# A change to a kernel

A Trainium2 kernel in raw Bass. Each change is traced through the code before it is run; then its result is given, and at the end why.

## The inputs

From the reference program:

~~~python
kernel_name = 'mk_perceiver_d2_seqx_r4_6875f8'
~~~

The reference program's inputs, by name, type and shape:

~~~text
x: float32 [2, 256, 256]
ctx_1024: float32 [2, 4096, 256]
L0_xattn_Wq: float32 [256, 512]
L0_xattn_Wk: float32 [256, 512]
L0_xattn_Wv: float32 [256, 512]
L0_xattn_Wo: float32 [512, 256]
L0_xattn_bo: float32 [256]
L0_attn_wq: float32 [256, 256]
L0_attn_wk: float32 [256, 256]
L0_attn_wv: float32 [256, 256]
L0_attn_wgq: float32 [256, 128]
L0_attn_wgk: float32 [256, 128]
L0_attn_wgv: float32 [256, 128]
L0_attn_r_out_w: float32 [128, 256]
L0_attn_gate_local_w: float32 [16, 16]
L0_attn_gate_remote_w: float32 [16, 16]
L0_attn_w_out: float32 [256, 256]
L0_ffn_gate_w: float32 [256, 8]
L0_ffn_w1: float32 [8, 256, 1024]
L0_ffn_b1: float32 [8, 1024]
L0_ffn_w2: float32 [8, 1024, 256]
L0_ffn_b2: float32 [8, 256]
L1_xattn_wq: float32 [256, 256]
L1_xattn_bq: float32 [256]
L1_xattn_wk: float32 [256, 256]
L1_xattn_bk: float32 [256]
L1_xattn_wv: float32 [256, 256]
L1_xattn_bv: float32 [256]
L1_xattn_wo: float32 [256, 256]
L1_xattn_bo: float32 [256]
L1_attn_w: float32 [256]
L1_attn_u: float32 [256]
L1_attn_mix_k: float32 [256]
L1_attn_mix_v: float32 [256]
L1_attn_mix_r: float32 [256]
L1_attn_Wk: float32 [256, 256]
L1_attn_Wv: float32 [256, 256]
L1_attn_Wr: float32 [256, 256]
L1_attn_Wo: float32 [256, 256]
L1_ffn_Wr: float32 [8, 256]
L1_ffn_W1: float32 [8, 256, 1024]
L1_ffn_W2: float32 [8, 1024, 256]
~~~

## The kernel

This version passes the check below. Parts that the changes do not touch are left out, as marked.

~~~python
import numpy as np
import concourse.bass as bass
from concourse import mybir
from contextlib import ExitStack
F32 = mybir.dt.float32
F32R = mybir.dt.float32r
U32 = mybir.dt.uint32
ALU = mybir.AluOpType
ACT = mybir.ActivationFunctionType
AX = mybir.AxisListType
B, S, D = 2, 256, 256
TOK = B * S
TT = TOK // 128
# ... lines 14 to 16 left out
KT = CHUNK // 128
# ... lines 18 to 36 left out
def perceiver(nc, ins, out, upto=6):
    ctx = ExitStack()
    with ctx:
# ... lines 40 to 50 left out
        x = sb("x", [128, TT, D])
# ... lines 52 to 62 left out
        c_in = sb("c_in", [128, KT, D])
# ... lines 64 to 72 left out
        bias = sb("bias", [128, 16])
        row = sb("row", [1, 256])
        bank = [ctx.enter_context(nc.psum_tensor(f"bank{i}", [128, 512], F32)) for i in (0, 1)]
# ... lines 76 to 84 left out
        CA = {c.layer: phase(f"ca{c.layer}", "w w0 whl qp q wo wop op res bias" + (" wT wTc pad clear" if c.layer else "")) for c in (X0, X1)}
# ... lines 86 to 90 left out
            def n(self, key, count):
                return count + self.base[key]
        POOL_HEADS, DVE_HEADS = (0, 1, 2, 4, 6, 7), (3, 5)
        def summed(i, h):
            key, mine = ("acc", POOL_HEADS) if h in POOL_HEADS else ("accd", DVE_HEADS)
            return key, (i * len(mine) + mine.index(h) + 1) * KT
        def max_counts(c, b):
            return dict(qh=c.heads, qhh=2 * c.groups, ql=c.heads, ctx=16 * NCH, tr=2 * NCH, ch=2 * NCH, cl=2 * NCH,
                        kp=c.tiles * NCH, kev=c.tiles * NCH, s=c.heads * NCH, red=c.heads * NCH,
                        m=1, mt=1, mr=1, md=16 if c.layer == 0 else 128)
        def att_counts(c, b):
            own = (dict(z=1, acc=len(POOL_HEADS) * KT * NCH, accd=len(DVE_HEADS) * KT * NCH, osb=0) if c.layer == 0
                   else dict(z=1 - b, acc=0, accd=0, osb=2))
            return dict(ctx=16 * NCH, tr=2 * NCH, ch=2 * NCH, cl=2 * NCH, vp=KT * NCH, v=KT * NCH, khi=c.groups * NCH,
# ... lines 105 to 107 left out
        signals = dict(qh="dve", qhh="act", ql="dve", ctx="sp", tr="pe", ch="act", cl="dve", kp="pe", kev="act", s="pe",
                       red="dve", m="dve", mt="pe", mr="act", md="act", z="pool", vp="pe", v="dve", khi="dve", kl="dve", kone="act",
                       p="act", pfree="pe", acc="pool", accd="dve", d="pe", rd="dve", o="dve", osb="act")
        def once(name, looped, rest=""):
            sems = {k: sem(f"{name}_{k}") for k in (*looped, *rest.split())}
            for k, e in looped.items():
                ahead[e].append(sems[k])
            return Phase(sems, {k: int(k in looped) for k in sems})
# ... lines 116 to 118 left out
        def runs(name, counts):
# ... lines 120 to 122 left out
            for c in (X0, X1):
                for b in range(B):
                    credit = {"s": c.hpt} if name == "max" else {"s": c.ups, **(dict(
                        acc=len(POOL_HEADS) * KT, accd=len(DVE_HEADS) * KT) if c.layer == 0 else {})}
# ... lines 127 to 130 left out
        ln_counts = dict(var=1, std=1, xn=TT, tr=1, xT=2)
# ... lines 132 to 172 left out
        la_GV = arena[:, 6976:7248].rearrange("p (b h d) -> p b h d", b=B, h=NHG)
        la_q = arena[:, 7248:9296].rearrange("p (h q) -> p h q", h=NHL)
        la_gq = arena[:, 9296:10320].rearrange("p (h q) -> p h q", h=NHG)
        la_S = arena[:, 10320:14416].rearrange("p (h k) -> p h k", h=NHL)
        la_PT = arena[:, 14416:18512]
        la_mask = arena[:, 18512:18768]
        la_lmask = arena[:, 18768:18896].rearrange("p (u n) -> p u n", u=2)
        la_m = arena[:, 18896:18920]
        la_r = arena[:, 18920:18944]
        la_rs = arena[:, 18944:18960]
        la_cb, la_cT = arena[:, 18992:19248], arena[:, 19248:19504]
        la_rq, la_rqT = arena[:, 19504:19632], arena[:, 19632:19760]
        la_xp = arena[:, 19760:20272].rearrange("p (f b c n) -> p f b c n", f=2, b=B, c=2)
        la_xs = qT[:, 0, 0:256].rearrange("p (f n) -> p f n", f=2)
        la_LS = P[:, 2, 0:512].rearrange("p (h n) -> p h n", h=NHG)
        la_LPT = P[:, 2, 512:1024]
        la_G = P[:, 3, 0:64].rearrange("p (f h) -> p f h", f=2)
        la_gcol = bias[:, 0:4].rearrange("p (f w) -> p f w", f=2)
        la_keys = [1 if t % 2 == 0 else 2 for t in range(TT)]
        la_bufs = [NHL * k * 128 // 1024 for k in la_keys]
        la_quads = [NHL * k // 4 + 1 for k in la_keys]
        def upto_t(counts, t):
            return sum(counts[:t])
        E, F = 8, 1024
        FM = F // 128
        gm = {k: sem("gm_" + k) for k in "w lp t ex cT cTc b2 done bt btc".split()}
        em = once("em", dict(w="sp", w1h="act", w1l="dve", w2h="act", w2l="dve", h="pe", g="act", hh="dve", hl="dve", y="pe", acc="dve"))
        cm = once("cm", dict(w="sp", w2="sp", h="pe", g="act", y="pe", yc="dve"), "lp t ex c pw pm pmc tr trc s res iota wr")
        gate_w = arena[:, 0:16].rearrange("p (f e) -> p f e", f=2)
        lg = arena[:, 16:48].rearrange("p (t e) -> p t e", t=TT)
        top8 = arena[:, 48:80].rearrange("p (t e) -> p t e", t=TT)
        idx8 = arena[:, 80:112].bitcast(U32).rearrange("p (t e) -> p t e", t=TT)
        idxf = arena[:, 112:144].rearrange("p (t e) -> p t e", t=TT)
        tw = arena[:, 144:152].rearrange("p (k t) -> p k t", k=2)
        comb = arena[:, 152:184].rearrange("p (t e) -> p t e", t=TT)
        ohtmp = arena[:, 184:248].rearrange("p (k t e) -> p k t e", k=2, t=TT)
        rank_e = arena[:, 248:280].rearrange("p (t e) -> p t e", t=TT)
        rank = arena[:, 280:288].rearrange("p (k t) -> p k t", k=2)
        tot = arena[:, 288:296]
        incl = arena[:, 296:304]
        combT = arena[0:8, 512:1024]
        b2sb = arena[0:8, 1024:1280]
        b1n = arena[0:64, 1280:1408]
        b1T = arena[:, 1408:1472]
        wr_nat = arena[0:8, 1472:1728]
        w1raw = arena[:, 2048:4096].rearrange("p (f n) -> p f n", f=2)
        w2raw = arena[:, 4096:6144].rearrange("p (k n) -> p k n", k=FM)
        h32 = arena[:, 6144:10240].rearrange("p (m t) -> p m t", m=FM)
        w1_hi, w1_lo = (w_split[:, 2 * n:2 * n + 2, :] for n in range(2))
        w2_hi, w2_lo = (q_lm[:, 8 * n:8 * n + 8, :] for n in range(2))
        h_hi = q_hi[:].rearrange("p h q -> p (h q)").rearrange("p (m t) -> p m t", m=FM)
        h_lo = q_hh[:].rearrange("p h q -> p (h q)").rearrange("p (m t) -> p m t", m=FM)
        rw = {k: sem("rw_" + k) for k in "w v we tr trc mx pj ev sr a a2 o out res".split()}
# ... lines 226 to 233 left out
        rw_vec = bias[:, 0:10].rearrange("p (n f) -> p n f", n=5)
        rw_wexp = bias[:, 10:12]
# ... lines 236 to 238 left out
        cw2 = arena[:, 4096:6144].rearrange("p (k n) -> p k n", k=FM)
        PA = arena[:, 6144:10240].rearrange("p (t s) -> p t s", t=TT)
        PW = arena[:, 10240:14336].rearrange("p (t s) -> p t s", t=TT)
        PWT = arena[:, 14336:18432].rearrange("p (e t) -> p e t", e=E)
        Ptmp = arena[:, 18432:20480].rearrange("p (n s) -> p n s", n=2)
        permT = qT[:, :, :].rearrange("p a t -> p (a t)").rearrange("p (f s) -> p f s", f=2)
        hT = c_in[:, :, :].rearrange("p a t -> p (a t)").rearrange("p (m s) -> p m s", m=FM)
        yS = V[:, :, :].rearrange("p a t -> p (a t)").rearrange("p (e d) -> p e d", e=E)
        iota_s = P[:, 2, :]
        before = P[:, 3, 0:128]
        @program.sync
        def _(sp):
            signal_ahead(sp, "sp")
            sp.dma_start(x[:], ins["x"].rearrange("b (u p) d -> p (b u) d", p=128)).then_inc(x_in, 16)
            def cross(c, stage):
                a = CA[c.layer]
                if c.layer == 0:
                    for n, w in enumerate(("Wq", "Wk", "Wv")):
                        sp.dma_start(w_raw[:, n], ins[f"L0_xattn_{w}"].rearrange("(f p) n -> p f n", p=128)).then_inc(a["w"], 16)
                    sp.dma_start(row[0:1, 0:D], ins["L0_xattn_bo"].rearrange("(a n) -> a n", a=1)).then_inc(a["bias"], 16)
                else:
                    sp.wait_ge(stage_done, BLOCK_ENGINES * stage)
                    for n, w in enumerate(("wq", "wk", "wv")):
                        sp.dma_start(w_nat[:, n], ins[f"L1_xattn_{w}"].rearrange("(o p) n -> p o n", p=128)).then_inc(a["w"], 16)
                    sp.dma_start(wo_nat, ins["L1_xattn_wo"].rearrange("(o p) n -> p o n", p=128)).then_inc(a["w"], 16)
                    sp.dma_start(row[0:1, 0:D], ins["L1_xattn_bo"].rearrange("(a n) -> a n", a=1)).then_inc(a["bias"], 16)
                    for n, w in enumerate(("bq", "bk")):
                        for f in range(2):
                            sp.dma_start(bias[:, 2 * n + f:2 * n + f + 1],
                                         ins[f"L1_xattn_{w}"][128 * f:128 * f + 128].rearrange("(p a) -> p a", a=1)).then_inc(a["bias"], 16)
                    sp.wait_ge(a["pad"], 1)
                    for g in range(4):
                        for j in range(4):
                            h = 4 * g + j
                            sp.dma_start(bias[32 * j:32 * j + 16, 4 + g:5 + g],
                                         ins["L1_xattn_bv"][16 * h:16 * h + 16].rearrange("(p a) -> p a", a=1)).then_inc(a["bias"], 16)
                for b in range(B):
                    chunks = ins["ctx_1024"][b].rearrange("(c k p) d -> c p k d", k=KT, p=128)
                    m, t = MAXP[c.layer, b], ATT[c.layer, b]
                    for ph in (m, t):
# ... lines 279 to 284 left out
                        with sp.Fori(0, NCH) as i:
                            sp.wait_ge(ph["tr"], ph.n("tr", 2 * i))
                            sp.dma_start(c_in[:], chunks[bass.ds(i, 1), :, :, :].rearrange("a p k d -> p (a k) d")).then_inc(ph["ctx"], 16)
                    if b == 1 and c.layer == 0:
                        sp.wait_ge(MAXP[0, 1]["ql"], MAXP[0, 1].n("ql", c.heads))
                        sp.dma_start(wout, ins["L0_xattn_Wo"].rearrange("(k p) n -> p k n", p=128)).then_inc(a["wo"], 16)
            def stage_free(n):
                sp.wait_ge(stage_done, BLOCK_ENGINES * n)
            def local_attention():
                stage_free(1)
                for n, w in enumerate(("wq", "wk", "wv")):
                    sp.dma_start(la_wqkv[:, n], ins[f"L0_attn_{w}"].rearrange("(f p) n -> p f n", p=128)).then_inc(la["w"], 16)
                for n, w in enumerate(("wgq", "wgk", "wgv")):
                    sp.dma_start(la_wg[:, n], ins[f"L0_attn_{w}"].rearrange("(f p) n -> p f n", p=128)).then_inc(la["w"], 16)
                sp.dma_start(la_rout, ins["L0_attn_r_out_w"]).then_inc(la["w"], 16)
                sp.dma_start(la_wout, ins["L0_attn_w_out"].rearrange("(f p) n -> p f n", p=128)).then_inc(la["w"], 16)
                for n, w in enumerate(("gate_local_w", "gate_remote_w")):
                    for f in range(2):
                        sp.dma_start(la_gcol[:, f, n:n + 1],
                                     ins[f"L0_attn_{w}"][8 * f:8 * f + 8, :].rearrange("h (d a) -> (h d) a", a=1)).then_inc(la["w"], 16)
            def dense_mixture():
                stage_free(2)
                sp.dma_start(gate_w, ins["L0_ffn_gate_w"].rearrange("(f p) e -> p f e", p=128)).then_inc(gm["w"], 16)
                sp.dma_start(b2sb, ins["L0_ffn_b2"]).then_inc(gm["w"], 16)
                sp.dma_start(b1n, ins["L0_ffn_b1"].rearrange("e (m p) -> (e m) p", p=128)).then_inc(gm["w"], 16)
                w1d = ins["L0_ffn_w1"].rearrange("e (f p) n -> e p f n", p=128)
                w2d = ins["L0_ffn_w2"].rearrange("e (k p) n -> e p k n", p=128)
                with sp.Fori(0, E) as e:
                    sp.wait_ge(em["w1l"], em.n("w1l", e))
                    sp.dma_start(w1raw, w1d[bass.ds(e, 1)].rearrange("a p f n -> p (a f) n")).then_inc(em["w"], 16)
                    sp.wait_ge(em["w2l"], em.n("w2l", e))
                    sp.dma_start(w2raw, w2d[bass.ds(e, 1)].rearrange("a p k n -> p (a k) n")).then_inc(em["w"], 16)
            def rwkv():
                stage_free(4)
                for n, w in enumerate(("Wk", "Wv", "Wr", "Wo")):
                    sp.dma_start(rw_nat[:, n], ins[f"L1_attn_{w}"].rearrange("(o p) n -> p o n", p=128)).then_inc(rw["w"], 16)
                for n, w in enumerate(("w", "u", "mix_k", "mix_v", "mix_r")):
                    for f in range(2):
                        sp.dma_start(rw_vec[:, n, f:f + 1], ins[f"L1_attn_{w}"][128 * f:128 * f + 128].rearrange("(p a) -> p a", a=1)).then_inc(rw["v"], 16)
            def chunk_mixture():
                stage_free(5)
                sp.dma_start(wr_nat, ins["L1_ffn_Wr"]).then_inc(cm["wr"], 16)
                w1d = ins["L1_ffn_W1"].rearrange("e (f p) n -> e p f n", p=128)
                w2d = ins["L1_ffn_W2"].rearrange("e (k p) n -> e p k n", p=128)
                with sp.Fori(0, E) as e:
                    sp.wait_ge(cm["h"], cm.n("h", FM * e))
                    sp.dma_start(cw1, w1d[bass.ds(e, 1)].rearrange("a p f n -> p (a f) n")).then_inc(cm["w"], 16)
                    sp.wait_ge(cm["y"], cm.n("y", e))
                    sp.dma_start(cw2, w2d[bass.ds(e, 1)].rearrange("a p k n -> p (a k) n")).then_inc(cm["w2"], 16)
            cross(X0, 0)
            if upto >= 2: local_attention()
            if upto >= 3: dense_mixture()
            if upto >= 4: cross(X1, 3)
            if upto >= 5: rwkv()
            if upto >= 6: chunk_mixture()
            sp.wait_ge(stage_done, BLOCK_ENGINES * upto)
            sp.dma_start(out.rearrange("b (u p) d -> p (b u) d", p=128), x[:]).then_inc(out_stored, 16)
            sp.wait_ge(out_stored, 16)
        @program.gpsimd
        def _(pool):
# ... lines 345 to 372 left out
            def cross(c, stage):
                for b in range(B):
                    t = ATT[c.layer, b]
                    if c.layer == 0:
                        if b == 1:
                            pool.wait_ge(ATT[0, 0]["d"], ATT[0, 0].n("d", 1))
                        pool.sem_inc(t["acc"], len(POOL_HEADS) * KT)
# ... lines 380 to 393 left out
                    with pool.Fori(0, NCH) as i:
                        for u in POOL_HEADS:
                            pool.wait_ge(t["p"], t.n("p", i * 8 + u + 1))
                            for k in range(KT):
                                pool.wait_ge(t["acc"], t.n("acc", summed(i, u)[1] - KT + k))
                                pool.tensor_tensor(acc_p[:, u, :], acc_p[:, u, :],
                                                   P[:, u % 4, k * S:(k + 1) * S], ALU.add).then_inc(t["acc"], 1)
# ... lines 401 to 437 left out
        def _(act):
# ... lines 439 to 443 left out
            def layer_norm(n):
# ... lines 445 to 448 left out
                act.activation(xnT[:, 0, :], bank[0][:], ACT.Copy).then_inc(ln["xT"], 1)
            def context_high(c, ph, f, i, dst):
                act.wait_ge(ph["tr"], ph.n("tr", 2 * i + f + 1))
                act.activation(c_hi[:, f, :], dst[:], ACT.Copy).then_inc(ph["ch"], 1)
            def cross(c, stage):
                a = CA[c.layer]
                if c.layer == 0:
                    act.wait_ge(a["w"], 48)
                    srcs = [w_raw[:, 1], w_raw[:, 2]]
                    for n, (src, hi) in enumerate(zip(srcs, (wk_hi, wv_hi))):
                        act.activation(hi, src, ACT.Copy).then_inc(a["w0"], 1)
                else:
                    for n in range(3):
                        act.wait_ge(a["wT"], n + 1)
                        pt = bank[n % 2]
                        if n == 0:
                            act.activation(w_raw[:, 0, 0, :], pt[:], ACT.Copy).then_inc(a["wTc"], 1)
                        else:
                            hi = (wk_hi, wv_hi)[n - 1]
                            act.activation(hi[:, :, 0:256], pt[:].rearrange("p (f n) -> p f n", f=2), ACT.Copy).then_inc(a["w0"], 1)
                for b in range(B):
                    m, t = MAXP[c.layer, b], ATT[c.layer, b]
                    for h0 in range(0, c.heads, c.hpg):
# ... lines 472 to 478 left out
                        for dst in (slice(0, 64), slice(64, 128)) if c.layer == 0 else (block(g, 0), block(g, 2)):
                            act.activation(q_hh[dst, h0:h0 + c.hpg, :],
                                           q_hi[r:r + c.rows, h0:h0 + c.hpg, :].bitcast(F32), ACT.Copy).then_inc(m["qhh"], 1)
# ... lines 482 to 487 left out
                    def keep(i, tiles):
                        for n in tiles:
# ... lines 490 to 492 left out
                            dst = Kst[c.layer][:, n, bass.ts(i, CHUNK)]
                            if c.layer == 0:
                                act.activation(dst, src, ACT.Copy)
                                act.activation(k_max[n % 2][:], src, ACT.Copy).then_inc(m["kev"], 1)
                            else:
                                act.activation(dst, src, ACT.Identity, bias=bias[:, 2 + n:3 + n])
                                act.activation(k_max[n % 2][:], src, ACT.Identity, bias=bias[:, 2 + n:3 + n]).then_inc(m["kev"], 1)
# ... lines 500 to 506 left out
                    with act.Fori(0, NCH - 1) as i:
# ... lines 508 to 510 left out
                    act.activation(shift[0:2 * c.heads, :], bank[0][0:2 * c.heads, 0:128], ACT.Copy).then_inc(m["mr"], 1)
# ... lines 512 to 520 left out
                    def keys(i, g):
                        tile, r = hidden_of(c, g)
                        act.activation(k_h1[g % 2][0:64, :], Kst[0][r:r + 64, tile, bass.ts(i, CHUNK)], ACT.Copy).then_inc(t["kone"], 1)
# ... lines 524 to 544 left out
                        keys(0, 1)
                    with act.Fori(0, NCH - 1) as i:
                        chunk(i)
                    chunk(NCH - 1, last=True)
                    if c.layer == 1:
                        act.wait_ge(t["pfree"], t.n("pfree", NCH * c.units + 4))
                        for k in range(2):
                            act.activation(P[:, 0, 512 * k:512 * k + 512], bank[k][:], ACT.Copy).then_inc(t["osb"], 1)
            def local_attention():
                act.wait_ge(la["gt"], 2)
                act.activation(la_gate, bank[2][:, 0:128].rearrange("p (t h) -> p t h", t=TT), ACT.Sigmoid).then_inc(la["g"], 1)
                for t in range(TT):
                    keys, quads = 128 * la_keys[t], upto_t(la_quads, t)
                    act.wait_ge(la["m"], 2 * t + 2)
                    for h in range(NHL):
                        last = act.activation(la_S[:, h, 0:keys], la_S[:, h, 0:keys], ACT.Exp, bias=la_m[:, h:h + 1])
                    for h in range(NHG):
                        last = act.activation(la_LS[:, h, :], la_LS[:, h, :], ACT.Exp, bias=la_m[:, NHL + h:NHL + h + 1])
                    last.then_inc(la["e"], 1)
                    for n in range(1, la_quads[t], 2):
                        act.wait_ge(la["tr"], quads + n + 1)
                        dst = la_LPT if n == la_quads[t] - 1 else la_PT[:, 512 * n:512 * n + 512]
                        act.activation(dst, bank[2 + n % 2][:], ACT.Copy).then_inc(la["pta"], 1)
# ... lines 568 to 583 stand in the diff
                act.wait_ge(rw["pj"], 6)
                for m in range(2):
                    act.activation(rw_sr[:, m].rearrange("p b t -> p (b t)"), bank[2 + m][:], ACT.Sigmoid).then_inc(rw["sr"], 1)
                act.wait_ge(rw["a"], 1)
                act.activation(rw_A[:], rw_A[:], ACT.Exp)
                act.activation(rw_Bc[:], rw_Bc[:], ACT.Exp)
                act.activation(rw_A2[:], rw_A2[:], ACT.Exp)
                act.activation(rw_B2[:], rw_B2[:], ACT.Exp).then_inc(rw["a2"], 1)
            def chunk_mixture():
                act.wait_ge(cm["t"], cm.n("t", 1))
                act.activation(tw[:, 1, :], tw[:, 0, :], ACT.Exp).then_inc(cm["ex"], 1)
                with act.Fori(0, E) as e:
# ... lines 596 to 602 stand in the diff
            cross(X0, 0)
            stage_end(act, 1)
            if upto >= 2:
                layer_norm(1)
                local_attention()
                stage_end(act, 2)
            if upto >= 3:
                layer_norm(2)
                dense_mixture()
                stage_end(act, 3)
            if upto >= 4:
                layer_norm(3)
                cross(X1, 3)
                stage_end(act, 4)
            if upto >= 5:
                layer_norm(4)
                rwkv()
                stage_end(act, 5)
            if upto >= 6:
                layer_norm(5)
                chunk_mixture()
                stage_end(act, 6)
        @program.tensor
        def _(pe):
            mm = nc.tensor.matmul
# ... lines 628 to 640 left out
            def three(dst, pairs):
                for n, (l, r) in enumerate(pairs):
                    last = mm(dst, l, r, start=(n == 0), stop=(n == len(pairs) - 1))
                return last
            def cross(c, stage):
# ... lines 646 to 661 left out
                for n in range(c.tiles):
                    if n >= 2:
                        pe.wait_ge(a["q"], n - 1)
                    for f in range(2):
                        last = mm(bank[2 + n % 2][:], wq[:, f, 128 * n:128 * n + 128], xnT[:, f, :], start=(f == 0), stop=(f == 1))
# ... lines 667 to 674 left out
                for b in range(B):
# ... lines 676 to 689 left out
                    def project(i, n):
# ... lines 691 to 696 left out
                        cols = slice(128 * n, 128 * n + 128)
                        pairs = [(w[:, f, cols], v[:, f, :]) for f in range(2)
                                 for w, v in ((wk_hi, c_hi), (wk_hi, c_lo), (wk_lo, c_hi))]
                        three(bank[2 + n % 2][:], pairs).then_inc(m["kp"], 1)
                    def maxima(i, n, heads):
                        pe.wait_ge(m["kev"], m.n("kev", c.tiles * i + n + 1))
                        for j in heads:
# ... lines 704 to 708 left out
                            for qt in range(2):
                                last = mm(score[h % 2][:, 512 * qt:512 * qt + 512], q_hi[:, h, 128 * qt:128 * qt + 128],
# ... lines 711 to 725 left out
                    with pe.Fori(0, NCH - 1) as i:
# ... lines 727 to 737 left out
                    for k in range(2):
                        for n in range(4):
                            mm(bank[k][:, 128 * n:128 * n + 128], zeros[:], zeros[:], start=(n == 0), stop=False, skip_group_check=True)
# ... lines 741 to 745 left out
                    def weigh(i, u):
                        if c.layer == 0:
# ... lines 748 to 750 left out
                            for k in range(KT):
                                for j in range(2):
                                    p = u // 2
                                    last = mm(bank[p // 2][64 * j:64 * j + 64, S * (p % 2):S * (p % 2) + S],
# ... lines 755 to 757 left out
                        else:
# ... lines 759 to 761 left out
                            for j in range(4):
                                last = mm(bank[g // 2][32 * j:32 * j + 32, S * (g % 2):S * (g % 2) + S],
# ... lines 764 to 766 left out
                    def chunk(i, first=False, last=False):
                        def values(k):
# ... lines 769 to 771 left out
                            cols = slice(128 * k, 128 * k + 128)
                            pairs = [(v[:, f, cols], w[:, f, 0:c.hid]) for f in range(2)
                                     for v, w in ((c_hi, wv_hi), (c_hi, wv_lo), (c_lo, wv_hi))]
                            three(bank[3][:, 0:c.hid], pairs).then_inc(t["vp"], 1)
                        def scores(u):
# ... lines 777 to 787 left out
                            if c.layer == 0:
                                hl, h1 = k_hl[g % 2], k_h1[g % 2]
                                for k in range(KT):
                                    o = score[u % 2][:, S * k:S * k + S]
                                    cols = slice(128 * k, 128 * k + 128)
                                    mm(o, hl[:, cols], q_hh[:, g, :], start=True, stop=False)
                                    last = mm(o, h1[0:65, cols], q_lm[0:65, g, :], start=False, stop=True)
                            else:
                                cols = slice(128 * (u % KT), 128 * (u % KT) + 128)
                                for j in range(0, 4, 2):
                                    h = 4 * g + j
                                    o = score[u % 2][:, S * j:S * j + 2 * S]
                                    last = mm(o, k_st[h // 2 % 4][:, cols], q_hh[:, h:h + 2, :], start=True, stop=True)
# ... lines 801 to 820 left out
                    with pe.Fori(1, NCH - 1) as i:
# ... lines 822 to 826 left out
                    if c.layer == 0:
# ... lines 828 to 830 left out
                        for h in range(8):
                            p, j = h // 2, h % 2
                            last = mm(score[0][64 * j:64 * j + 64, S * p:S * p + S], ones[:, 0:64], acc_p[:, h, :],
                                      start=True, stop=True, tile_position=(0, 64 * j))
                        last.then_inc(t["d"], 1)
                    else:
                        pe.wait_ge(t["osb"], t.n("osb", 2))
                        for k in range(2):
                            last = mm(score[0][:, 512 * k:512 * k + 512], den_pick[:], P[:, 0, 512 * k:512 * k + 512], start=True, stop=True)
# ... lines 840 to 842 left out
                pe.wait_ge(a["bias"], 16 if c.layer == 0 else 16 * 21)
                pe.wait_ge(ATT[c.layer, 1]["o"], ATT[c.layer, 1].n("o", 4))
                for n in range(TT):
                    if n >= 2:
                        pe.wait_ge(a["res"], n - 1)
                    for k in range(4):
                        mm(bank[2 + n % 2][:, 0:D], oT[:, k, 128 * n:128 * n + 128], wout[:, k, :], start=(k == 0), stop=False)
                    mm(bank[2 + n % 2][:, 0:D], ones[0:1, :], row[0:1, 0:D], start=False, stop=True).then_inc(a["op"], 1)
            def local_attention():
                pe.wait_ge(la["w"], 192)
                step = [0]
                def project(pairs, out=None):
# ... lines 855 to 859 left out
                    for k, (l, r) in enumerate(pairs):
                        last = mm(bank[2 + n % 2][:, 0:width], l, r, start=(k == 0), stop=(k == len(pairs) - 1))
# ... lines 862 to 877 left out
                for t in range(TT):
                    for f in range(2):
                        last = mm(bank[2][:, 32 * t:32 * t + 32], la_QT[:, f, 128 * t:128 * t + 128], la_G[:, f, :],
# ... lines 881 to 884 left out
                for t in range(TT):
# ... lines 886 to 888 left out
                    for n in range(la_bufs[t]):
                        if bufs >= 2:
                            pe.wait_ge(la["sb"], bufs - 1)
                        for h in range(hpb):
                            hh = n * hpb + h
                            last = mm(score[bufs % 2][:, keys * h:keys * h + keys], la_q[:, hh, :],
                                      la_KT[:, hh // 8, b * S:b * S + keys], start=True, stop=True)
# ... lines 896 to 899 left out
                    for h in range(NHG):
                        last = mm(bank[1][:, LAT * h:LAT * h + LAT], la_gq[:, h, :], la_GKT[:, b * LAT:b * LAT + LAT], start=True, stop=True)
# ... lines 902 to 918 left out
                    for h in range(NHL):
                        for k in range(nk):
                            blk = h * nk + k
                            mm(bank[0][:, 17 * h:17 * h + 17], la_PT[:, 128 * blk:128 * blk + 128], la_V[:, 2 * b + k, h, :],
                               start=(k == 0), stop=(k == nk - 1))
                    for h in range(0, NHG, 2):
                        last = mm(bank[0][:, 272 + 17 * h:306 + 17 * h], la_LPT[:, 64 * h:64 * h + 128],
# ... lines 926 to 930 left out
                    mm(bank[1][:, 256:512], la_rqT, la_rout, start=True, stop=True).then_inc(la["rem"], 1)
# ... lines 932 to 936 left out
                    for f in range(2):
                        last = mm(bank[1][:, 256:512], la_cT[:, 128 * f:128 * f + 128], la_wout[:, f, :], start=(f == 0), stop=(f == 1))
                    last.then_inc(la["out"], 1)
            def logits(g, n, w):
                pe.wait_ge(LN[n]["xT"], LN[n].n("xT", 2))
                for t in range(TT):
                    for f in range(2):
                        last = mm(bank[2][:, E * t:E * t + E], xnT[:, f, 128 * t:128 * t + 128], w[:, f, :], start=(f == 0), stop=(f == 1))
                last.then_inc(g["lp"], 1)
            def dense_mixture():
                pe.wait_ge(gm["w"], 48)
                logits(gm, 2, gate_w)
                nc.tensor.transpose(bank[3][:, 0:64], b1n, ident[0:64, 0:64]).then_inc(gm["bt"], 1)
                pe.wait_ge(gm["cT"], 1)
                for t in range(TT):
                    last = nc.tensor.transpose(bank[2][0:8, 128 * t:128 * t + 128], comb[:, t, :], ident[:])
                last.then_inc(gm["cTc"], 1)
                pe.wait_ge(gm["b2"], 1)
                for t in range(TT):
                    last = mm(score[0][:, D * t:D * t + D], combT[:, 128 * t:128 * t + 128], b2sb, start=True, stop=True)
                last.then_inc(gm["done"], 1)
                pe.wait_ge(gm["done"], 2)
                with pe.Fori(0, E) as e:
                    pe.wait_ge(em["w1l"], em.n("w1l", e + 1))
                    for m in range(FM):
                        if m < 2:
                            pe.wait_ge(em["g"], em.n("g", FM * e))
                        else:
                            pe.wait_ge(em["g"], em.n("g", FM * e + m - 1))
# ... lines 966 to 972 stand in the diff
                            pe.wait_ge(em["acc"], em.n("acc", TT * e))
# ... lines 974 to 981 stand in the diff
                for n in range(4):
                    if n >= 2:
                        pe.wait_ge(rw["trc"], n - 1)
                    for f in range(2):
                        for o in range(2):
                            last = nc.tensor.transpose(bank[n % 2][:, 256 * f + 128 * o:256 * f + 128 * o + 128],
                                                       rw_nat[:, n, o, 128 * f:128 * f + 128], ident[:])
                    last.then_inc(rw["tr"], 1)
                pe.wait_ge(rw["trc"], 4)
                for n, (w, src) in enumerate(((0, rw_xk), (1, rw_xv), (2, rw_xr))):
                    pe.wait_ge(rw["mx"], n + 1)
                    for m in range(2):
                        dst = (score[0][:, 512 * m:512 * m + 512], score[1][:, 512 * m:512 * m + 512], bank[2 + m][:])[n]
                        for f in range(2):
                            last = mm(dst, rw_W[:, w, f, 128 * m:128 * m + 128], src[:, f].rearrange("p b t -> p (b t)"),
                                      start=(f == 0), stop=(f == 1))
                        last.then_inc(rw["pj"], 1)
                pe.wait_ge(rw["o"], 1)
                for t in range(TT):
                    if t >= 2:
                        pe.wait_ge(rw["res"], t - 1)
                    b, u = t // 2, t % 2
                    for f in range(2):
                        last = mm(bank[t % 2][:, 0:D], rw_out[:, f, b, 128 * u:128 * u + 128], rw_W[:, 3, f, :], start=(f == 0), stop=(f == 1))
                    last.then_inc(rw["out"], 1)
            def chunk_mixture():
# ... lines 1008 to 1016 left out
                for t in range(TT):
                    for k in range(t + 1):
                        mm(bank[3][:, 8 * t:8 * t + 8], ones[:] if k < t else before, comb[:, k, :], start=(k == 0), stop=(k == t))
                for k in range(TT):
                    last = mm(bank[3][:, 32:40], ones[:], comb[:, k, :], start=(k == 0), stop=(k == TT - 1))
                last.then_inc(cm["c"], 1)
                pe.wait_ge(cm["pw"], cm.n("pw", TT))
                for n in range(4):
                    f, half = n // 2, n % 2
                    for t in range(TT):
                        last = mm(score[n // 2][:, 512 * half:512 * half + 512], xn[:, t, 128 * f:128 * f + 128],
                                  PA[:, t, 512 * half:512 * half + 512], start=(t == 0), stop=(t == TT - 1))
                    last.then_inc(cm["pm"], 1)
                for e in range(E):
# ... lines 1031 to 1034 left out
                pe.wait_ge(cm["trc"], cm.n("trc", 1 + E))
                pe.wait_ge(cm["pmc"], cm.n("pmc", 4))
                with pe.Fori(0, E) as e:
                    pe.wait_ge(cm["w"], cm.n("w", 16 * e + 16))
                    for m in range(FM):
                        if m < 2:
                            pe.wait_ge(cm["g"], cm.n("g", FM * e))
                        else:
                            pe.wait_ge(cm["g"], cm.n("g", FM * e + m - 1))
                        for f in range(2):
                            last = mm(bank[m % 2][:, 0:128], cw1[:, f, 128 * m:128 * m + 128], permT[:, f, bass.ts(e, 128)],
                                      start=(f == 0), stop=(f == 1))
                        last.then_inc(cm["h"], 1)
                    pe.wait_ge(cm["g"], cm.n("g", FM * e + FM))
                    pe.wait_ge(cm["w2"], cm.n("w2", 16 * e + 16))
                    pe.wait_ge(cm["yc"], cm.n("yc", e))
                    for k in range(FM):
                        last = mm(bank[2][:, 0:D], hT[:, k, :], cw2[:, k, :], start=(k == 0), stop=(k == FM - 1))
                    last.then_inc(cm["y"], 1)
                pe.wait_ge(cm["yc"], cm.n("yc", E))
                for t in range(TT):
                    if t >= 2:
                        pe.wait_ge(cm["res"], cm.n("res", t - 1))
                    for e in range(E):
                        last = mm(bank[t % 2][:, 0:D], PWT[:, e, 128 * t:128 * t + 128], yS[:, e, :], start=(e == 0), stop=(e == E - 1))
# ... lines 1060 to 1086 left out
        def _(dve):
# ... lines 1088 to 1093 left out
            def layer_norm(n):
# ... lines 1095 to 1104 left out
                for t in range(TT):
                    v.tensor_scalar(xn[:, t, :], x[:, t, :], mv[:, t, 0:1], rstd[:, t:t + 1], ALU.subtract, ALU.mult).then_inc(ln["xn"], 1)
# ... lines 1107 to 1109 left out
            def context_low(ph, f, i, src):
                dve.wait_ge(ph["ch"], ph.n("ch", 2 * i + f + 1))
                v.tensor_tensor(c_lo[:, f, :], src[:], c_hi[:, f, :].bitcast(F32), ALU.subtract).then_inc(ph["cl"], 1)
            def cross(c, stage):
                a = CA[c.layer]
                if c.layer == 0:
                    for n, (hi, lo) in enumerate(((wk_hi, wk_lo), (wv_hi, wv_lo))):
                        dve.wait_ge(a["w0"], n + 1)
                        v.tensor_tensor(lo, w_raw[:, n + 1], hi.bitcast(F32), ALU.subtract).then_inc(a["whl"], 1)
                else:
                    link(v.memset(bias[:, 4:8], 0.0))
# ... lines 1121 to 1127 left out
                    for n, (hi, lo) in enumerate(((wk_hi, wk_lo), (wv_hi, wv_lo))):
                        dve.wait_ge(a["w0"], n + 1)
                        v.tensor_tensor(lo[:, :, 0:256], bank[(n + 1) % 2][:].rearrange("p (f n) -> p f n", f=2),
                                        hi[:, :, 0:256].bitcast(F32), ALU.subtract).then_inc(a["whl"], 1)
                    dve.wait_ge(a["bias"], 16 * 21)
                for n in range(c.tiles):
# ... lines 1134 to 1136 left out
                    else:
                        v.tensor_scalar(qT[:, 2 + n, :], bank[2 + n % 2][:], bias[:, n:n + 1], c.scale, ALU.add, ALU.mult).then_inc(a["q"], 1)
# ... lines 1139 to 1144 left out
                for b in range(B):
# ... lines 1146 to 1153 left out
                    for h in range(c.heads):
# ... lines 1155 to 1157 left out
                        v.scalar_tensor_tensor(out=q_lm[0:64, h, :] if c.layer == 0 else q_hh[block(g, 1), h, :],
                                               in0=qT[rows, qt0 + h // c.hpt, toks],
                                               scalar=mask[rows, h % c.hpt:h % c.hpt + 1], in1=q_hi[rows, h, :].bitcast(F32),
                                               op0=ALU.mult, op1=ALU.subtract).then_inc(m["ql"], 1)
                    def reduce(i, heads):
                        for h in heads:
                            dve.wait_ge(m["s"], m.n("s", i * c.heads + h + 1))
                            v.tensor_reduce(mx[:, bass.ds(i, 1), 2 * h:2 * h + 2], score[h % 2][:].rearrange("p (q k) -> p q k", q=2),
# ... lines 1166 to 1171 left out
                    with dve.Fori(0, NCH - 1) as i:
# ... lines 1173 to 1181 left out
                    def split(i, g):
                        n = i * c.groups + g
                        tile, r = hidden_of(c, g)
                        src = Kst[c.layer][r:r + c.rows, tile, bass.ts(i, CHUNK)]
# ... lines 1186 to 1194 left out
                        v.tensor_tensor(rest, src, high.bitcast(F32), ALU.subtract).then_inc(t["kl"], 1)
# ... lines 1196 to 1237 left out
                    with dve.Fori(0, NCH - 1) as i:
# ... lines 1239 to 1248 left out
                    else:
                        v.reciprocal(P[:, 1, :], score[0][:]).then_inc(t["rd"], 1)
                        dve.wait_ge(t["rd"], t.n("rd", 1))
                        for k in range(4):
                            link(v.tensor_tensor(oT[:, k, toks], bank[k // 2][:, S * (k % 2):S * (k % 2) + S], P[:, 1, S * k:S * k + S],
                                                 ALU.mult))
                            v.tensor_scalar(oT[:, k, toks], oT[:, k, toks], bias[:, 4 + k:5 + k], None, ALU.add).then_inc(t["o"], 1)
                for n in range(TT):
                    dve.wait_ge(a["op"], n + 1)
                    v.tensor_tensor(x[:, n, :], bank[2 + n % 2][:, 0:D], x[:, n, :], ALU.add).then_inc(a["res"], 1)
            def local_attention():
# ... lines 1260 to 1274 left out
                for n, (dst, width) in enumerate(dsts):
# ... lines 1276 to 1332 left out
            def top_two(g):
                dve.wait_ge(g["lp"], 1)
                link(v.tensor_copy(lg, bank[2][:, 0:E * TT].rearrange("p (t e) -> p t e", t=TT)))
# ... lines 1336 to 1340 left out
                link(last)
                link(v.tensor_copy(idxf, idx8))
                v.tensor_tensor(tw[:, 0, :], top8[:, :, 1], top8[:, :, 0], ALU.subtract).then_inc(g["t"], 1)
                dve.wait_ge(g["ex"], 1)
                link(v.tensor_scalar(tw[:, 0, :], tw[:, 1, :], 1.0, None, ALU.add))
                link(v.reciprocal(tw[:, 0, :], tw[:, 0, :]))
                link(v.tensor_tensor(tw[:, 1, :], tw[:, 0, :], tw[:, 1, :], ALU.mult))
            def dense_mixture():
                dve.wait_ge(gm["bt"], 1)
                v.tensor_copy(b1T, bank[3][:, 0:64]).then_inc(gm["btc"], 1)
                for f in range(2):
                    last = v.tensor_copy(c_hi[:, f, :], xnT[:, f, :])
                link(last)
                last = v.tensor_tensor(c_lo[:], xnT, c_hi[:].bitcast(F32), ALU.subtract)
                link(last)
                top_two(gm)
                for t in range(TT):
                    for k in range(2):
                        last = v.tensor_scalar(ohtmp[:, k, t, :], iota8[:], idxf[:, t, k:k + 1], tw[:, k, t:t + 1], ALU.is_equal, ALU.mult)
                link(last)
                v.tensor_tensor(comb, ohtmp[:, 0], ohtmp[:, 1], ALU.add).then_inc(gm["cT"], 1)
                dve.wait_ge(gm["cTc"], 1)
                v.tensor_copy(combT, bank[2][0:8, :]).then_inc(gm["b2"], 1)
# ... lines 1364 to 1385 stand in the diff
                    dve.wait_ge(rw["tr"], n + 1)
                    v.tensor_copy(rw_W[:, n], bank[n % 2][:].rearrange("p (f n) -> p f n", f=2)).then_inc(rw["trc"], 1)
                xt = xnT.rearrange("p f (b t) -> p f b t", b=B)
                v.memset(rw_xp[:, :, :, 0:1], 0.0)
                for f in range(2):
                    last = v.tensor_copy(rw_xp[:, f, :, 1:S], xt[:, f, :, 0:S - 1])
                link(last)
                link(v.tensor_tensor(full(rw_d), xnT.rearrange("p f t -> p (f t)"), full(rw_xp), ALU.subtract))
                dve.wait_ge(rw["v"], 160)
                for n, dst in enumerate((rw_xk, rw_xv, rw_xr)):
                    for f in range(2):
                        last = v.scalar_tensor_tensor(out=dst[:, f], in0=rw_d[:, f], scalar=rw_vec[:, 2 + n, f:f + 1],
                                                      in1=rw_xp[:, f], op0=ALU.mult, op1=ALU.add)
                    last.then_inc(rw["mx"], 1)
                dve.wait_ge(rw["we"], 1)
                link(v.tensor_scalar(rw_wexp, rw_wexp, -1.0, None, ALU.mult))
                v.memset(rw_o[:, :, :, 0:1], NEG)
                v.memset(rw_p[:, :, :, 0:1], 0.0)
                link(v.memset(rw_q[:, :, :, 0:1], 0.0))
                dve.wait_ge(rw["pj"], 4)
                v.tensor_copy(full(rw_k), score[0][:])
                link(v.tensor_copy(full(rw_v), score[1][:]))
                for m in range(2):
# ... lines 1409 to 1418 left out
                for m in range(2):
                    v.tensor_tensor(rw_A[:, m], rw_o[:, m, :, 0:S], rw_no[:, m], ALU.subtract)
                    v.tensor_tensor(rw_Bc[:, m], rw_Bc[:, m], rw_no[:, m], ALU.subtract)
                    v.scalar_tensor_tensor(out=rw_A2[:, m], in0=rw_o[:, m, :, 0:S], scalar=rw_wexp[:, m:m + 1],
                                           in1=rw_o[:, m, :, 1:S + 1], op0=ALU.add, op1=ALU.subtract)
                    last = v.tensor_tensor(rw_B2[:, m], rw_k[:, m], rw_o[:, m, :, 1:S + 1], ALU.subtract)
# ... lines 1425 to 1443 left out
                for t in range(TT):
                    dve.wait_ge(rw["out"], t + 1)
                    v.tensor_tensor(x[:, t, :], bank[t % 2][:, 0:D], x[:, t, :], ALU.add).then_inc(rw["res"], 1)
            def chunk_mixture():
# ... lines 1448 to 1458 left out
                link(v.tensor_tensor(incl, incl, tot, ALU.subtract))
# ... lines 1460 to 1477 left out
                for e in range(E):
                    dve.wait_ge(cm["tr"], cm.n("tr", e + 2))
                    v.tensor_copy(PWT[:, e, :], bank[2 + e % 2][:]).then_inc(cm["trc"], 1)
                with dve.Fori(0, E) as e:
                    dve.wait_ge(cm["y"], cm.n("y", e + 1))
                    v.tensor_copy(yS[:, bass.ds(e, 1), :].rearrange("p a d -> p (a d)"), bank[2][:, 0:D]).then_inc(cm["yc"], 1)
                for t in range(TT):
                    dve.wait_ge(cm["s"], cm.n("s", t + 1))
                    v.tensor_tensor(x[:, t, :], bank[t % 2][:, 0:D], x[:, t, :], ALU.add).then_inc(cm["res"], 1)
# ... lines 1487 to 1518 left out
def kernel(**inputs):
# ... lines 1520 to 1527 left out
    out = nc.dram_tensor("out_x", (B, S, D), F32, kind="ExternalOutput").ap()
# ... lines 1529 to 1531 left out
~~~

## The check

Each version is built for the chip and then run in the instruction-level simulator with its race detector on. The run must end, and the outputs must be finite and agree with the reference within bounds. A version can fail by a data race, a semaphore race, a deadlock, NaN or inf, wrong values, a read of memory that it has not written, or a refusal by the build. The simulator fills memory that was never written with NaN and refuses most reads of bytes that still belong to an earlier tile.

## Change 1, to the kernel above

~~~diff
--- before.py
+++ after.py
@@ -568,16 +568,25 @@
             def dense_mixture():
                 act.wait_ge(gm["t"], 1)
                 act.activation(tw[:, 1, :], tw[:, 0, :], ACT.Exp).then_inc(gm["ex"], 1)
-                with act.Fori(0, E) as e:
-                    act.wait_ge(em["w"], em.n("w", 32 * e + 32))
+                def high_w1(e):
+                    act.wait_ge(em["w"], em.n("w", 32 * e + 16))
                     act.wait_ge(em["h"], em.n("h", FM * e))
                     act.activation(w1_hi, w1raw, ACT.Copy).then_inc(em["w1h"], 1)
-                    act.wait_ge(em["y"], em.n("y", TT * e))
-                    act.activation(w2_hi, w2raw, ACT.Copy).then_inc(em["w2h"], 1)
+                def expert(e, last=False):
                     for m in range(FM):
                         act.wait_ge(em["h"], em.n("h", FM * e + m + 1))
                         act.wait_ge(em["hl"], em.n("hl", FM * e))
-                        act.activation(h32[:, m, :], bank[m % 2][:], ACT.Gelu, bias=b1T[:, bass.ds(e * FM + m, 1)]).then_inc(em["g"], 1)
+                        act.activation(h32[:, m, :], bank[m % 2][:], ACT.Gelu_apprx_tanh, bias=b1T[:, bass.ds(e * FM + m, 1)]).then_inc(em["g"], 1)
+                        if m == 1:
+                            act.wait_ge(em["w"], em.n("w", 32 * e + 32))
+                            act.wait_ge(em["y"], em.n("y", TT * e))
+                            act.activation(w2_hi, w2raw, ACT.Copy).then_inc(em["w2h"], 1)
+                    if not last:
+                        high_w1(e + 1)
+                high_w1(0)
+                with act.Fori(0, E - 1) as e:
+                    expert(e)
+                expert(E - 1, last=True)
             def rwkv():
                 act.wait_ge(rw["v"], 160)
                 act.activation(rw_wexp, rw_vec[:, 0, :], ACT.Exp).then_inc(rw["we"], 1)
@@ -596,7 +605,7 @@
                     for m in range(FM):
                         act.wait_ge(cm["h"], cm.n("h", FM * e + m + 1))
                         act.wait_ge(cm["y"], cm.n("y", e))
-                        act.activation(hT[:, m, :], bank[m % 2][:, 0:128], ACT.Gelu).then_inc(cm["g"], 1)
+                        act.activation(hT[:, m, :], bank[m % 2][:, 0:128], ACT.Gelu_apprx_tanh).then_inc(cm["g"], 1)
             signal_ahead(act, "act")
             act.wait_ge(const_ready, 1)
             layer_norm(0)
@@ -966,7 +975,6 @@
                         cols = slice(128 * m, 128 * m + 128)
                         three(bank[m % 2][:], [(w[:, f, cols], r[:, f, :]) for f in range(2)
                                                for w, r in ((w1_hi, c_hi), (w1_hi, c_lo), (w1_lo, c_hi))]).then_inc(em["h"], 1)
-                    pe.wait_ge(em["hl"], em.n("hl", FM * e + FM))
                     pe.wait_ge(em["w2l"], em.n("w2l", e + 1))
                     for t in range(TT):
                         if t < 2:
@@ -974,8 +982,13 @@
                         else:
                             pe.wait_ge(em["acc"], em.n("acc", TT * e + t - 1))
                         cols = slice(128 * t, 128 * t + 128)
-                        three(bank[2 + t % 2][:, 0:D], [(h[:, k, cols], w[:, k, :]) for k in range(FM)
-                                                        for h, w in ((h_hi, w2_hi), (h_hi, w2_lo), (h_lo, w2_hi))]).then_inc(em["y"], 1)
+                        for k in range(FM):
+                            if t == 0:
+                                pe.wait_ge(em["hl"], em.n("hl", FM * e + k + 1))
+                            for n, (h, w) in enumerate(((h_hi, w2_hi), (h_hi, w2_lo), (h_lo, w2_hi))):
+                                last = mm(bank[2 + t % 2][:, 0:D], h[:, k, cols], w[:, k, :],
+                                          start=(k == 0 and n == 0), stop=(k == FM - 1 and n == 2))
+                        last.then_inc(em["y"], 1)
             def rwkv():
                 pe.wait_ge(rw["w"], 64)
                 pe.wait_ge(LN[4]["xT"], LN[4].n("xT", 2))
@@ -1364,22 +1377,30 @@
                 dve.wait_ge(gm["done"], 1)
                 v.tensor_tensor(x[:], score[0][:].rearrange("p (t d) -> p t d", t=TT), x[:], ALU.add).then_inc(gm["done"], 1)
                 dve.wait_ge(gm["done"], 2)
-                with dve.Fori(0, E) as e:
+                def low_w1(e):
                     dve.wait_ge(em["w1h"], em.n("w1h", e + 1))
                     v.tensor_tensor(w1_lo, w1raw, w1_hi.bitcast(F32), ALU.subtract).then_inc(em["w1l"], 1)
-                    dve.wait_ge(em["w2h"], em.n("w2h", e + 1))
-                    v.tensor_tensor(w2_lo, w2raw, w2_hi.bitcast(F32), ALU.subtract).then_inc(em["w2l"], 1)
+                def expert(e, last=False):
                     dve.wait_ge(em["y"], em.n("y", TT * e))
                     for m in range(FM):
                         dve.wait_ge(em["g"], em.n("g", FM * e + m + 1))
                         v.tensor_copy(h_hi[:, m, :], h32[:, m, :]).then_inc(em["hh"], 1)
                         dve.wait_ge(em["hh"], em.n("hh", FM * e + m + 1))
                         v.tensor_tensor(h_lo[:, m, :], h32[:, m, :], h_hi[:, m, :].bitcast(F32), ALU.subtract).then_inc(em["hl"], 1)
+                        if m == 3:
+                            dve.wait_ge(em["w2h"], em.n("w2h", e + 1))
+                            v.tensor_tensor(w2_lo, w2raw, w2_hi.bitcast(F32), ALU.subtract).then_inc(em["w2l"], 1)
+                    if not last:
+                        low_w1(e + 1)
                     for t in range(TT):
                         dve.wait_ge(em["y"], em.n("y", TT * e + t + 1))
                         dve.wait_ge(em["acc"], em.n("acc", TT * e))
                         v.scalar_tensor_tensor(out=x[:, t, :], in0=bank[2 + t % 2][:, 0:D], scalar=comb[:, t, bass.ds(e, 1)],
                                                in1=x[:, t, :], op0=ALU.mult, op1=ALU.add).then_inc(em["acc"], 1)
+                low_w1(0)
+                with dve.Fori(0, E - 1) as e:
+                    expert(e)
+                expert(E - 1, last=True)
             def rwkv():
                 full = lambda a: a.rearrange("p m b t -> p (m b t)")
                 for n in range(4):
~~~

### Trace

1. Inventory of the diff.
- ACT `dense_mixture`: the loop becomes `high_w1(0)`, `Fori(0, E - 1)` over `expert(e)`, and `expert(E - 1, last=True)`. The single wait `32 * e + 32` on `em["w"]` splits into `32 * e + 16` (before reading w1raw) and `32 * e + 32` (before reading w2raw, at m == 1). Gelu becomes Gelu_apprx_tanh.
- ACT `chunk_mixture`: the same function change, output hT.
- PE: the wait for all of hl goes; a per-k wait on `em["hl"]` enters at t == 0; `three` becomes an explicit loop into bank[2], bank[3].
- DVE: w1_lo is made one expert ahead, w2_lo at m == 3, with a peeled last expert.
- The sync program and the declaration of `em` are not altered.

2. Semaphore bases. `em = once("em", dict(w="sp", ...))` gives every looped key base 1 and one increment ahead by its engine. So `em.n("w", 16)` is 17, `em.n("w", 32)` is 33, and `em.n("w1l", 0)` is 1, met by the increment ahead.

3. PE loop, matmul grouping. For t = 0, k = 0, n = 0 start is true; stop is true at k = 7, n = 2. That makes 24 matmuls in one group, in the same order as the earlier comprehension. For t = 1..3 the hl wait is absent; does anything cover it? PE already waited for `FM * e + 8` at k = 7 of t = 0 on its own queue, so all h_hi and h_lo slices are written. h_hi is covered too, since DVE waits on hh before the subtraction that increments hl.

4. h_hi overwritten too early? DVE waits `em["y"] >= n(TT * e)` before m = 0 of expert e. For e = 1 that is y count 4, all four outputs of expert 0. Closed by that line. For h32, ACT waits `em["hl"] >= n(FM * e)`, so the previous expert's slices have been read.

5. w1_hi and w1_lo one expert ahead. `high_w1(e + 1)` waits `em["h"] >= n(8 * (e + 1))`. The last increment of h for expert e comes after all its w1_hi and w1_lo reads on PE, which itself waited on w1l = e + 1, so DVE's read of w1_hi is finished. `low_w1(e + 1)` waits w1h = e + 2, which follows that h count, so w1_lo is free. Both buffers hold.

6. w2_hi and w2_lo. ACT at m == 1 waits y = 4e, by which PE has used w2_hi of expert e - 1, and PE had waited for w2l = e, so DVE had read it. DVE writes w2_lo at m == 3 after w2h = e + 1 and after its own y = 4e wait. Order holds.

7. Deadlock? For e = 0: ACT makes w1_hi, DVE makes w1_lo, PE fills bank 0 and bank 1 (m = 0, 1), ACT gives g = 1, 2, then w2_hi. PE m = 2 needs g = 1 and m = 3 needs g = 2. ACT continues, and DVE at m == 3 needs g = 4 and w2h = 1, both available. PE then has w2l = 1 and hl rising to 8. DVE goes into `low_w1(1)`, needing w1h = 2; ACT gives it after h = 8 and the DMA of w1 for expert 1, which SP issues after w1l = 1. No y of expert 0 is needed on that path. For e = 3 the same picture holds: SP's w1 DMA 4 needs w1l = 4 and comes behind the w2 DMA 3, which needed w2l = 3, given during expert 2. For e = 7, `last` omits both lookaheads, and SP issued 8 pairs; the counts match. No cycle.

8. PSUM. Bank 0 and 1 for expert e + 1 are gated by g = 8(e + 1); bank 2 and 3 reuse is gated by acc, `TT * e` for the first of the pair and `TT * e + t - 1` after. ACT's w2 copy touches SBUF only. No new bank conflict appears.

9. The split wait on `em["w"]`. The question is whether count 16 identifies the w1raw load. SP runs for e = 0:
`sp.wait_ge(em["w1l"], em.n("w1l", e))`, value 1, met ahead; DMA into w1raw, +16.
`sp.wait_ge(em["w2l"], em.n("w2l", e))`, value 1, met ahead; DMA into w2raw, +16 on the same `em["w"]`.
Nothing between the two waits for w1raw to land. Both are in flight, 1 MiB each, both adding to one semaphore.

10. ACT waits for 17. The increments come from both transfers. The Trainium skill's DMA page ("Why a DMA increments its semaphore by 16 and not by 1") says a DMA's engines finish independently and that with two DMAs in flight on one semaphore a wait can pass before the first has fully landed, since the second's early completions fill the count. For instance, 12 engines done with w1raw and 4 of those also done with w2raw give 1 + 12 + 4 = 17, while 4 engines still owe partitions of w1raw. Being on one SP queue does not help; the same page says completion is not FIFO per issuing engine.

11. Does another line close it? Between the wait for 17 and `act.activation(w1_hi, w1raw, ACT.Copy)` stands only `em["h"] >= n(0)`, met ahead. DVE's subtraction from w1raw waits only on w1h. Nothing waits for 33 first. The old wait, 33, was the total of both and so had no ambiguity.

12. Middle trip, e = 3: ACT's `high_w1(4)` waits 1 + 32 * 4 + 16 = 145. The w1 DMA 4 is issued after w1l = 4. The w2 DMA 4 needs w2l = 4, given by DVE at m == 3 of expert 3, before ACT reaches `high_w1(4)`. Again both may be in flight. The waits for 32e + 32 are full totals, as SP cannot issue w1 DMA e + 1 before w1l = e + 1... that signal comes from `low_w1(e)`, which runs before ACT's m == 1 wait of expert e.

13. Correction to step 12: therefore w1 DMA e + 1 is held only by SP's program order behind the issue of w2 DMA e, not its landing. With w1l = e + 1 reached early, DMA w1(e + 1) can be in flight while ACT waits 32e + 32 for w2(e). For e = 0: w1l reaches 2 once `low_w1(0)` ends, and w1 DMA 1 may add to the count toward 33. This second wait is ambiguous as well.

14. Values and operands. Gelu_apprx_tanh takes the same SBUF bias and PSUM input; its difference from Gelu is small, and the reference's form is not printed. The register expressions `e + 1` and the integer E - 1 fit the same calls.

15. Weighing. Buffers, PSUM and liveness hold. The fault is that waits at 32e + 16 and 32e + 32 can be met by increments of different DMAs, starting at the first wait of expert 0. It precedes any data consequence. The forecast is a semaphore race, the remaining doubt being whether the simulator treats completions of one queue as ordered.

Verdict before the run: it fails with a semaphore race (chance of passing: 14 in 100).

### Result

The version failed with a semaphore race.

~~~text
SemaphoreRace: Activation (I-1661) waits for semaphore $204 em_w >= 17, which can be met by SP (I-168) (incremented it to 17) and also by SP (I-170) (incremented it to 33): on hardware the wait may pass after either.
~~~

## Trying a fix

Steps 9 to 13 found this fault. Activation's wait for `em_w >= 17` is the `32 * e + 16` wait at expert 0; SP's I-168 and I-170, reaching 17 and 33, are the w1raw and w2raw loads. Each load needs its own semaphore, as `cm` already has.

~~~diff
--- before.py
+++ after.py
@@ -197,5 +197,5 @@
         FM = F // 128
         gm = {k: sem("gm_" + k) for k in "w lp t ex cT cTc b2 done bt btc".split()}
-        em = once("em", dict(w="sp", w1h="act", w1l="dve", w2h="act", w2l="dve", h="pe", g="act", hh="dve", hl="dve", y="pe", acc="dve"))
+        em = once("em", dict(w="sp", w2="sp", w1h="act", w1l="dve", w2h="act", w2l="dve", h="pe", g="act", hh="dve", hl="dve", y="pe", acc="dve"))
         cm = once("cm", dict(w="sp", w2="sp", h="pe", g="act", y="pe", yc="dve"), "lp t ex c pw pm pmc tr trc s res iota wr")
         gate_w = arena[:, 0:16].rearrange("p (f e) -> p f e", f=2)
@@ -314,5 +314,5 @@
                     sp.dma_start(w1raw, w1d[bass.ds(e, 1)].rearrange("a p f n -> p (a f) n")).then_inc(em["w"], 16)
                     sp.wait_ge(em["w2l"], em.n("w2l", e))
-                    sp.dma_start(w2raw, w2d[bass.ds(e, 1)].rearrange("a p k n -> p (a k) n")).then_inc(em["w"], 16)
+                    sp.dma_start(w2raw, w2d[bass.ds(e, 1)].rearrange("a p k n -> p (a k) n")).then_inc(em["w2"], 16)
             def rwkv():
                 stage_free(4)
@@ -570,5 +570,5 @@
                 act.activation(tw[:, 1, :], tw[:, 0, :], ACT.Exp).then_inc(gm["ex"], 1)
                 def high_w1(e):
-                    act.wait_ge(em["w"], em.n("w", 32 * e + 16))
+                    act.wait_ge(em["w"], em.n("w", 16 * e + 16))
                     act.wait_ge(em["h"], em.n("h", FM * e))
                     act.activation(w1_hi, w1raw, ACT.Copy).then_inc(em["w1h"], 1)
@@ -579,5 +579,5 @@
                         act.activation(h32[:, m, :], bank[m % 2][:], ACT.Gelu_apprx_tanh, bias=b1T[:, bass.ds(e * FM + m, 1)]).then_inc(em["g"], 1)
                         if m == 1:
-                            act.wait_ge(em["w"], em.n("w", 32 * e + 32))
+                            act.wait_ge(em["w2"], em.n("w2", 16 * e + 16))
                             act.wait_ge(em["y"], em.n("y", TT * e))
                             act.activation(w2_hi, w2raw, ACT.Copy).then_inc(em["w2h"], 1)
~~~

Each semaphore now has one load in flight: SP issues the next w1 load after `w1l` and the next w2 load after `w2l`, and both signals follow ACT's wait for the previous load. Counts become 16 per expert over the base of 1. The new risks are one more semaphore in the budget, whose full use is not printed, and the tanh form of Gelu against the value bounds. Both look moderate. Chance of passing: 83 in 100.

The patched version passed the check.

The run confirms that the shared count was the only fault this check found, and that the added semaphore fits and the tanh GELU stays within bounds; the patched version was not run on a chip. The patch cures the fault: it adds no order between the two loads, and keeps the lookahead and the later `w2raw` wait. It gives up only one more semaphore. The wait on `w2`, the change's second shared-count wait, was not tested alone.

## Why change 1 failed

The deciding rule comes from the Trainium skill's DMA page: a DMA's data is known to have landed only when its full 16 has arrived, and while two loads in flight share a semaphore, a count short of their total does not show that either load's 16 is complete. Before the change, the single wait for `32 * e + 32` was the total of both loads, and the next `w1raw` load needed `w1l`, hence `w1h`, which ACT signalled only after that wait. A chip could be harmed: ACT may copy a `w1raw` whose partitions have not all landed (not run).

The trace in hindsight. The forecast before the change's run was right, and steps 9 to 11 decided it. Step 12 is false in "given by DVE at m == 3 of expert 3, before ACT reaches `high_w1(4)`": ACT's last GELUs of expert 3 wait on `h` and the previous expert's `hl`, so nothing orders the two. Step 12 is also false in "The waits for 32e + 32 are full totals", which step 13 corrects. That second race is absent from the patched version, where `em["w2"]` counts only `w2raw`. The message settles step 15's doubt for this wait: the checker does not take the two loads' increments of `em_w` as ordered, though SP issued both. Step 14's GELU doubt closes in the simulator only, as the patched version keeps `Gelu_apprx_tanh`.

To carry over. When a wait for the total of two DMAs on one semaphore is split into partial waits, check for each wait whether a DMA that it does not count (the second DMA for the first wait, the next trip's first DMA for the last) can be issued both before the wait passes and before the DMAs that it counts have landed; if it can, the count does not identify which data landed.
